# A change to a kernel

A Trainium2 kernel in raw Bass. Each change is traced through the code before it is run; then its result is given, and at the end why.

## The inputs

From the reference program:

~~~python
kernel_name = 'mk_adj_ffn_d1_adj_r2_f9a23a'
~~~

The reference program's inputs, by name, type and shape:

~~~text
x: float32 [64, 128, 128]
adj: int32 [128, 128]
L0_gnn_W: float32 [4, 128, 32]
L0_gnn_a: float32 [4, 64]
L0_ffn_Wr: float32 [128, 8]
L0_ffn_br: float32 [8]
L0_ffn_W1: float32 [8, 128, 256]
L0_ffn_b1: float32 [8, 256]
L0_ffn_W2: float32 [8, 256, 128]
L0_ffn_b2: float32 [8, 128]
L0_ffn_gamma: float32 [128]
L0_ffn_beta: float32 [128]
~~~

## The kernel

This version passes the check below. Parts that the changes do not touch are left out, as marked.

~~~python
from contextlib import ExitStack
import concourse.bass as bass
from concourse import mybir
F32 = mybir.dt.float32
BF16 = mybir.dt.bfloat16
U32 = mybir.dt.uint32
I32 = mybir.dt.int32
ALU = mybir.AluOpType
ACT = mybir.ActivationFunctionType
AX = mybir.AxisListType
P = 128
HEADS, HS = 4, 32
COLS = HS + 2
WHC = HEADS * COLS
AVS = 64
AVW = 128
PARTS = 3
GRP = 4
EPS = 1e-5
ALPHA = 0.2
MASK = -float(2 ** 53)
R_EJ, R_EI, R_HOT, R_MAX = 0, PARTS, 2 * PARTS, 2 * PARTS + PARTS * HEADS
def gat_moe_kernel(nc, x, adj, gat_w, gat_a, wr, br, w1, b1, w2, b2, gamma, beta,
                   ident_c, select_c, onehot_c, iota_c, ej_dram, em_dram, mix_dram, out):
    NB = x.shape[0]
    E, _, FF = w1.shape
    FC = FF // P
    GROUPS = NB // GRP
    HALF = NB // 2
    HG = GROUPS // 2
    HCOLS = HALF * HEADS
    CAP = float(-(-NB * P * 5 // (4 * E)))
    SLOTW = FF + FC
    MIX_LOTS = ((0, 2), (2, 4), (4, GROUPS))
    X_LOADS = ((0, 2 * GRP), (2 * GRP, HALF), (HALF, NB))
    with ExitStack() as ctx:
        def sb(name, shape, dt=F32):
            return ctx.enter_context(nc.sbuf_tensor(name, shape, dt))
        def sem(name):
            return ctx.enter_context(nc.semaphore(name))
        X = sb("X", [P, NB * P])
        WH = sb("WH", [P, NB * WHC + AVW - COLS])
        ROWS = sb("ROWS", [P, NB * 512], BF16)
        LX = sb("LX", [P, NB * P], BF16)
        LM = sb("LM", [P, NB * P], BF16)
        ident = sb("ident", [P, P])
        identb = sb("identb", [P, P], BF16)
        ident4 = sb("ident4", [P, 512], BF16)
        mask4 = sb("mask4", [P, 512], BF16)
        sel_ej = sb("sel_ej", [P, P], BF16)
        wx = sb("wx", [P, WHC])
        stats = sb("stats", [P, 2, GRP * 6])
        mv = sb("mv", [P, 2, GRP * 2])
        rstd = sb("rstd", [P, 2, GRP])
        mv2 = sb("mv2", [P, NB * 2])
        rstd2 = sb("rstd2", [P, NB])
        neg_half = sb("neg_half", [P, GRP])
        zero = sb("zero", [P, GRP])
        shift = sb("shift", [P, 2, GRP])
        slot_a = sb("slot_a", [P, 2, 512])
        slot_b = sb("slot_b", [P, 2, 512])
        mx = sb("mx", [P, NB * HEADS])
        res1 = sb("res1", [P, P])
        partsT = sb("partsT", [P, 2 * PARTS, P], BF16)
        lre = sb("lre", [P, 2, 512])
        dif = sb("dif", [P, 2, 512])
        prb = sb("prb", [P, 2, 512])
        rec = sb("rec", [P, 2, 2 * HEADS])
        hexp = sb("hexp", [P, 2, 512])
        elu = sb("elu", [P, 2, 512])
        zs = sb("zs", [P, 2, 512])
        zsum = sb("zsum", [P, NB])
        parts = elu[:, 0, 0:PARTS * P].bitcast(BF16).rearrange("p (n c) -> p n c", c=P)
        srow = zs[:, :, :].rearrange("p a b -> p (a b)")[:, 0:5 * P].rearrange("p (n c) -> p n c", c=P)
        onehotf, selectf = lre[:, 0, :], lre[:, 1, 0:P]
        abc, wa = dif[:, 0, 0:2 * P], dif[:, 1, 0:2 * P]
        onehot = prb[:, 0, 0:256].bitcast(BF16)
        adji, maskf = hexp[:, 0, 0:P].bitcast(I32), hexp[:, 1, 0:P]
        table_at = 0
        def table(words, rows=NB * 3 // 4):
            nonlocal table_at
            table_at += 2 * words
            assert table_at <= rows * 512
            return ROWS[:, table_at - 2 * words:table_at].bitcast(F32)
# ... lines 85 to 106 left out
        PS = ctx.enter_context(nc.psum_tensor("PS", [P, 8, 512], F32))
        ld_x = [sem(f"ld_x{n}") for n in range(len(X_LOADS))]
        ld_c, ld_adj, ld_w, ld_f = sem("ld_c"), sem("ld_adj"), sem("ld_w"), sem("ld_f")
# ... lines 110 to 117 left out
        a_stats, a_mv, a_rstd = sem("a_stats"), sem("a_mv"), sem("a_rstd")
        a_xn_v, a_xn_a, a_shift = sem("a_xn_v"), sem("a_xn_a"), sem("a_shift")
        a_xnT, a_xT, a_wh, a_kept = sem("a_xnT"), sem("a_xT"), sem("a_wh"), sem("a_kept")
        s_parts, s_turned, s_kept = sem("s_parts"), sem("s_turned"), sem("s_kept")
# ... lines 122 to 131 left out
        f_mv, f_rs, f_y, f_xb, f_o = (sem(f"f_{n}") for n in ("mv", "rs", "y", "xb", "o"))
        stored = [sem("stored0"), sem("stored1")]
        VB = GRP // 2
        VA = GRP - VB
        def wait(eng, s, n):
            if isinstance(n, int) and n <= 0:
                return
            eng.wait_ge(s, n)
        def wait_apart(eng, s, n):
            if not isinstance(n, int):
                eng.reg_alu(counts[eng], n - 1, 1, ALU.add)
                n = counts[eng]
                eng.wait_ge(setup_done, 1)
                eng.wait_ge(setup_done, 1)
            wait(eng, s, n)
        def groups(eng, step, lo, hi, peel, drain, between=None):
            for n in range(lo, lo + peel):
                step(n, n % 2)
            if between:
                between()
            with eng.Fori((lo + peel) // 2, hi // 2) as i:
                for q in range(2):
                    step(i * 2 + q, q)
            for n in range(hi, hi + drain):
                step(n, n % 2)
        def due(n, lo=0, hi=GROUPS):
            return not isinstance(n, int) or lo <= n < hi
        def last_groups(g):
            return isinstance(g, int) and g >= GROUPS - 2
        def at(n, width, count=1):
            return bass.ds(n * width, width * count)
        def batches(tile, b, count=GRP):
            return tile[:, at(b, P, count)]
        def experts(engine, at_token, count):
            _, values = nc.values_load_multi_w_load_instructions(
                ids[0:1, bass.ds(at_token, count)], engines=[engine], min_val=0, max_val=E - 1,
                skip_runtime_bounds_check_because="they are positions among the E columns that max_index found")
            return values
        def y_of(q, k, j):
            return PS[:, 4 + 2 * q + k // 2, ((k % 2) * 2 + j) * P:((k % 2) * 2 + j + 1) * P]
        def hid(k):
            return prb[:, k, :] if k < 2 else hexp[:, k - 2, :]
        def heads(tile, b, count, lo, hi):
            v = tile[:, at(b, WHC, count)].rearrange("p (n c) -> p n c", c=COLS)
            return v[:, :, lo:hi]
        counts = {e: e.alloc_register("count") for e in (nc.gpsimd, nc.vector)}
        block = ctx.enter_context(nc.Block())
        @block.sync
        def _(sp):
            for c, (b, e) in enumerate(X_LOADS):
                if c == 1:
                    sp.dma_start(wx[:, :].rearrange("p (h c) -> p h c", c=COLS)[:, :, 0:HS],
                                 gat_w.rearrange("h f d -> f h d")).then_inc(ld_w, 16)
                    sp.dma_start(abc[:, :], gat_a.rearrange("h d -> (h d)").partition_broadcast(P)).then_inc(ld_w, 16)
                    sp.dma_start(adji[:, :], adj).then_inc(ld_adj, 16)
                    sp.wait_ge(ld_c, 48)
                    sp.wait_ge(ld_w, 32)
                    sp.wait_ge(ld_adj, 16)
                sp.dma_start(X[:, b * P:e * P].rearrange("p (b f) -> p b f", f=P),
                             x[b:e].rearrange("b p f -> p b f")).then_inc(ld_x[c], 16)
            sp.wait_ge(zeroed_late, 1)
            for t in (LX, LM):
                sp.dma_start(t[:, :], ROWS[:, NB * 256:NB * 256 + NB * P]).then_inc(lx_zeroed, 16)
            sp.wait_ge(hot_cast, 1)
            sp.wait_ge(zeroed, 2)
            sp.wait_ge(lx_zeroed, 32)
            hot = onehot[R_HOT:R_MAX, :].unsqueeze(1).to_broadcast([R_MAX - R_HOT, NB, 512])
            sp.dma_start(ROWS[R_HOT:R_MAX, :].rearrange("p (b c) -> p b c", c=512), hot).then_inc(hot_laid, 16)
            rows = lambda t, r: t[r:r + PARTS, :].rearrange("p (b c) -> p b c", c=P)
            for dst, r in ((LX, R_EI), (LM, R_EI), (LM, R_MAX)):
                one = onehot[r:r + PARTS, 0:P].unsqueeze(1).to_broadcast([PARTS, NB, P])
                sp.dma_start(rows(dst, r), one).then_inc(hot_laid, 16)
            for c in range(2):
                rows = slice(c * HCOLS, (c + 1) * HCOLS)
                sp.wait_ge(s_kept, c + 1)
                sp.dma_start(ej_dram[:, rows, :].rearrange("p r t -> r p t"), partsT[:, 0:PARTS, :]).then_inc(ej_out, 16)
                sp.wait_ge(ej_out, 16 * (c + 1))
                sp.dma_start(ROWS[R_EJ:R_EI, c * HALF * 512:(c + 1) * HALF * 512],
                             ej_dram[:, rows, :].rearrange("p r t -> p (r t)")).then_inc(ej_rows[c], 16)
                for p, dst in ((p, t) for t in (LX, LM) for p in range(PARTS)):
                    r0 = R_HOT + HEADS * p
                    sp.dma_start(dst[r0:r0 + HEADS, c * HALF * P:(c + 1) * HALF * P].rearrange("h (b t) -> h b t", t=P),
# ... lines 214 to 244 left out
            def store(n, q):
                wait(sp, f_o, GRP * (n + 1))
                sp.dma_start(out[bass.ds(n * GRP, GRP)].rearrange("b p f -> p b f"),
                             elu[:, q, :].rearrange("p (b f) -> p b f", f=P)).then_inc(stored[q], 16)
            groups(sp, store, 0, GROUPS, 2, 0)
            for q in range(2):
                sp.wait_ge(stored[q], 16 * GROUPS // 2)
        @block.gpsimd
        def _(pool):
            as3 = lambda v: v.rearrange("p (b f) -> p b f", f=P)
            def inverse_std(n, q, done):
                nc.gpsimd.tensor_scalar(rstd[:, q, :], mv[:, q, 1:2 * GRP:2], EPS, None, ALU.add).then_inc(done, 1)
                wait(pool, done, 2 * n + 1)
                nc.gpsimd.tensor_tensor(rstd[:, q, :], rstd[:, q, :], neg_half[:, :], ALU.pow).then_inc(done, 1)
            def normalise(n, dst, mean, inv, done):
                wide = lambda v: v.unsqueeze(2).to_broadcast([P, GRP, P])
                nc.gpsimd.tensor_tensor(as3(dst), as3(batches(X, n * GRP)), wide(mean), ALU.subtract).then_inc(done, 1)
                wait_apart(pool, done, 2 * n + 1)
                nc.gpsimd.tensor_tensor(as3(dst), as3(dst), wide(inv), ALU.mult).then_inc(done, 1)
            rows32 = ROWS[:, :].bitcast(U32)
            nc.gpsimd.memset(neg_half[:, :], -0.5).then_inc(setup_done, 1)
            nc.gpsimd.memset(zero[:, :], 0.0).then_inc(zero_set, 1)
            pool.wait_ge(setup_done, 1)
            nc.gpsimd.memset(rows32[:, NB * 128:], 0).then_inc(zeroed_late, 1)
            def a_step(n, q):
                wait(pool, a_xn_v, VB * (n - 1))
                wait(pool, a_xn_a, VA * (n - 1))
                wait_apart(pool, a_mv, GRP * (n + 1))
                inverse_std(n, q, a_rstd)
                wait(pool, a_rstd, 2 * (n + 1))
                nc.gpsimd.tensor_tensor(shift[:, q, 0:VA], mv[:, q, 2 * VB:2 * GRP:2], rstd[:, q, VB:GRP],
                                        ALU.mult).then_inc(a_shift, 1)
                wait_apart(pool, a_shift, 2 * n + 1)
                nc.gpsimd.tensor_tensor(shift[:, q, 0:VA], zero[:, 0:VA], shift[:, q, 0:VA], ALU.subtract).then_inc(a_shift, 1)
            groups(pool, a_step, 0, GROUPS, 2, 0)
            def x_step(n, q):
# ... lines 281 to 288 left out
                if due(g):
                    wait(pool, x_rs, 2 * (g + 1))
                    if not last_groups(g):
                        wait_apart(pool, x_zt, g - 1)
                        normalise(g, zs[:, r, :], mv[:, r, 0:2 * GRP:2], rstd[:, r, :], x_z)
                    nc.gpsimd.tensor_copy(rstd2[:, at(g, GRP)], rstd[:, r, :]).then_inc(x_keep, 1)
            groups(pool, x_step, 0, GROUPS, 6, 5)
            def f_step(n, q):
                if due(n):
                    wait_apart(pool, f_r1, GRP * (n - 1))
                    if isinstance(n, int) and n == 0:
                        pool.wait_ge(x_el, GROUPS)
                        pool.wait_ge(ld_f, 16 * (8 + FC))
                    normalise(n, slot_a[:, q, :], mv2[:, at(n, 2 * GRP)].rearrange("p (b s) -> p b s", s=2)[:, :, 0],
                              rstd2[:, at(n, GRP)], f_z)
                    for c, (g, _) in enumerate(MIX_LOTS):
                        if isinstance(n, int) and n == g:
                            pool.wait_ge(mix_in[c], 16)
                    wait_apart(pool, f_z, 2 * (n + 1))
                    nc.gpsimd.tensor_tensor(slot_a[:, q, :], slot_a[:, q, :], batches(B2M, n * GRP), ALU.add).then_inc(f_zb, 1)
                    if isinstance(n, int) and n == MIX_LOTS[-1][0] - 1:
                        pool.wait_ge(mix_in[-1], 16)
                    wait_apart(pool, f_o, GRP * (n - 1))
                    nc.gpsimd.tensor_tensor(as3(lre[:, q, :]), as3(batches(X, n * GRP)),
                                            betab[:, :].unsqueeze(1).to_broadcast([P, GRP, P]), ALU.add).then_inc(f_xb, 1)
                if due(n - 1):
                    wait_apart(pool, f_mv, GRP * n)
                    inverse_std(n - 1, 1 - q, f_rs)
            groups(pool, f_step, 0, GROUPS, 4, 1)
        @block.vector
        def _(dve):
            linked = [0]
            def link(ins):
                linked[0] += 1
                ins.then_inc(chain, 1)
                dve.wait_ge(chain, linked[0])
            nc.vector.memset(ROWS[:, NB * 128:NB * 256].bitcast(U32), 0).then_inc(zeroed, 1)
            nc.vector.memset(ones[:, :], 1.0).then_inc(ones_set, 1)
            nc.vector.memset(WH[:, NB * WHC:], 0.0).then_inc(ones_set, 1)
            dve.wait_ge(ld_w, 32)
            wv = wx[:, :].rearrange("p (h c) -> p h c", c=COLS)
            av = abc[:, :].rearrange("p (h s d) -> p h s d", h=HEADS, s=2)
            tv = wa[:, :].rearrange("p (s h d) -> p s h d", s=2, h=HEADS)
            for s in range(2):
                link(nc.vector.tensor_tensor(tv[:, s], wv[:, :, 0:HS], av[:, :, s, :], ALU.mult))
                nc.vector.tensor_reduce(wv[:, :, HS + 1 - s:HS + 2 - s], tv[:, s], AX.X, ALU.add).then_inc(wx_ready, 1)
            dve.wait_ge(ld_c, 48)
            nc.vector.tensor_copy(identb[:, :], ident[:, :]).then_inc(consts, 1)
            nc.vector.tensor_copy(onehot[:, :], onehotf[:, :]).then_inc(hot_cast, 1)
            def scores_constants():
                nc.vector.tensor_copy(ident4[:, :].rearrange("p (r c) -> p r c", c=P),
                                      ident[:, :].unsqueeze(1).to_broadcast([P, 4, P])).then_inc(consts, 1)
                nc.vector.tensor_copy(sel_ej[:, :], selectf[:, :]).then_inc(consts, 1)
                dve.wait_ge(ld_adj, 16)
                link(nc.vector.tensor_copy(maskf[:, :], adji[:, :]))
                link(nc.vector.tensor_scalar(maskf[:, :], maskf[:, :], 0.0, MASK, ALU.is_le, ALU.mult))
                nc.vector.tensor_copy(mask4[:, :].rearrange("p (r c) -> p r c", c=P),
                                      maskf[:, :].unsqueeze(1).to_broadcast([P, 4, P])).then_inc(consts, 1)
            def group_stats(n, q, done, done_mv):
                wait(dve, done_mv, GRP * (n - 1))
                for k in range(GRP):
                    nc.vector.bn_stats(stats[:, q, 6 * k:6 * k + 6], batches(X, n * GRP + k, 1)).then_inc(done, 1)
            def group_mv(n, q, done, done_mv, used, uses):
                wait(dve, done, GRP * (n + 1))
                wait_apart(dve, used, uses)
                for k in range(GRP):
                    nc.vector.bn_aggr(mv[:, q, 2 * k:2 * k + 2], stats[:, q, 6 * k:6 * k + 6]).then_inc(done_mv, 1)
            def a_step(n, q):
                for c, (b, _) in enumerate(X_LOADS):
                    if isinstance(n, int) and n * GRP == b:
                        dve.wait_ge(ld_x[c], 16)
                if due(n):
                    group_stats(n, q, a_stats, a_mv)
                    group_mv(n, q, a_stats, a_mv, a_shift, 2 * (n - 1))
                if due(n - 1):
                    wait(dve, a_xnT, n - 2)
                    wait_apart(dve, a_rstd, 2 * n)
                    for k in range(VB):
                        nc.vector.tensor_scalar(slot_a[:, 1 - q, k * P:k * P + P], batches(X, (n - 1) * GRP + k, 1),
                                                mv[:, 1 - q, 2 * k:2 * k + 1], rstd[:, 1 - q, k:k + 1], ALU.subtract,
                                                ALU.mult).then_inc(a_xn_v, 1)
            def split(values, first):
                v3 = lambda v: v.rearrange("p (n o) -> p n o", o=1)
                link(nc.vector.tensor_copy(v3(parts[:, first, :]), values))
                link(nc.vector.tensor_tensor(v3(res1[:, :]), values, v3(parts[:, first, :]), ALU.subtract))
                link(nc.vector.tensor_copy(parts[:, first + 1, :], res1[:, :]))
                nc.vector.tensor_tensor(parts[:, first + 2, :], res1[:, :], parts[:, first + 1, :],
                                        ALU.subtract).then_inc(s_parts, 1)
            def ej_parts(c):
                dve.wait_ge(a_kept, GROUPS * (c + 1))
                if c:
                    dve.wait_ge(s_turned, c)
                ej = heads(WH, c * HALF, HALF, HS, HS + 1)
                split(ej, 0)
                dve.wait_ge(s_turned, c + 1)
                if c:
                    dve.wait_ge(ej_out, 16 * c)
                nc.vector.tensor_copy(partsT[:, 0:PARTS, :].rearrange("p a b -> p (a b)"),
                                      PS[:, 7, 0:PARTS * P // 2].bitcast(BF16)).then_inc(s_kept, 1)
                link(nc.vector.memset(ej, 1.0))
            groups(dve, a_step, 0, HG, 4, 0)
            groups(dve, a_step, HG, GROUPS, 4, 1, between=lambda: ej_parts(0))
            scores_constants()
            ej_parts(1)
            def t_step(n, q):
                for k in range(GRP):
                    b = n * GRP + k
                    wait(dve, t_ps, b + 1)
                    nc.vector.tensor_reduce(mx[:, at(b, HEADS)], PS[:, k, :].rearrange("p (h j) -> p h j", j=P),
                                            AX.X, ALU.max).then_inc(t_mx, 1)
            def em_parts(c):
                dve.wait_ge(t_mx, HALF * (c + 1))
                dve.wait_ge(s_turned, 2 + c)
                s3 = lambda v: v.rearrange("p (n o) -> p n o", o=1)
                mc = mx[:, c * HCOLS:(c + 1) * HCOLS]
                ei = heads(WH, c * HALF, HALF, HS + 1, HS + 2)
                top, lr, low, rmax, eir = (srow[:, n, :] for n in range(5))
                link(nc.vector.tensor_tensor(s3(top), s3(mc), ei, ALU.add))
                link(nc.vector.scalar_tensor_tensor(lr, top, 1 / ALPHA, top, ALU.mult, ALU.max))
                link(nc.vector.scalar_tensor_tensor(rmax, mc, MASK / 2, lr, ALU.is_ge, ALU.mult))
                link(nc.vector.tensor_scalar(low, mc, MASK / 2, -MASK, ALU.is_lt, ALU.mult))
                link(nc.vector.scalar_tensor_tensor(rmax, low, 1 / ALPHA - 1, rmax, ALU.mult, ALU.add))
                link(nc.vector.tensor_tensor(s3(eir), s3(low), ei, ALU.add))
                split(s3(eir), 0)
                dve.wait_ge(s_parts, 2 + 2 * c + 1)
                split(s3(rmax), PARTS)
            def em_keep(c):
                dve.wait_ge(s_turned, 2 + c + 1)
                dve.wait_ge(ej_out if c == 0 else em_out, 32 if c == 0 else 16)
                nc.vector.tensor_copy(partsT[:, :, :].rearrange("p a b -> p (a b)"),
                                      PS[:, 7, 0:PARTS * P].bitcast(BF16)).then_inc(s_kept, 1)
            groups(dve, t_step, 0, HG, 2, 0)
            em_parts(0)
            groups(dve, t_step, HG, GROUPS, 2, 0, between=lambda: em_keep(0))
            def pair(u, half, g, q):
                bank = 4 + half
                avp = PS[:, bank, :].rearrange("p (n c) -> p n c", c=AVS)
                wait(dve, x_av, 2 * u + 2)
                if not isinstance(u, int) or u >= 2:
                    wait(dve, x_hn, u - 1)
                nc.vector.reciprocal(rec[:, half, :].rearrange("p (n o) -> p n o", o=1), avp[:, :, HS:HS + 1]).then_inc(x_rec, 1)
# ... lines 430 to 432 left out
                nc.vector.tensor_tensor(
                    slot_a[:, q, half * 256:half * 256 + 256].rearrange("p (n d) -> p n d", d=HS), avp[:, :, 0:HS],
                    rec[:, half, :].unsqueeze(2).to_broadcast([P, 2 * HEADS, HS]), ALU.mult).then_inc(x_hn, 1)
            def normal_z(g, r):
                wait(dve, x_rs, 2 * (g + 1))
                wait(dve, x_zt, g - 1)
                for j in range(GRP):
                    ins = nc.vector.tensor_scalar(zs[:, r, j * P:j * P + P], batches(X, g * GRP + j, 1),
                                                  mv[:, r, 2 * j:2 * j + 1], rstd[:, r, j:j + 1],
                                                  ALU.subtract, ALU.mult)
                    if j >= GRP - 2:
                        ins.then_inc(x_z, 1)
            def b1_beside():
                dve.wait_ge(b1_turned, 1)
                nc.vector.tensor_copy(W1T.rearrange("p (e c) -> p e c", c=SLOTW)[:, :, FF:SLOTW],
                                      PS[:, 2, 0:E * FC].rearrange("p (e c) -> p e c", c=FC)).then_inc(b1_laid, 1)
            def x_step(n, q):
                for k in range(GRP):
# ... lines 451 to 459 left out
                    if k == 0 and due(n - 3, hi=GROUPS - 1):
                        g, r = n - 3, 1 - q
                        group_mv(g, r, x_st, x_mv, x_keep, g - 1)
                        wait(dve, x_mv, GRP * (g + 1))
                        nc.vector.tensor_copy(mv2[:, at(g, 2 * GRP)], mv[:, r, :]).then_inc(x_kmv, 1)
                    if k == 1 and due(n - 2):
                        g = n - 2
# ... lines 467 to 485 left out
                    if k == 3 and isinstance(n, int):
# ... lines 487 to 490 left out
                        if n == GROUPS + 1:
                            group_mv(n - 2, q, x_st, x_mv, x_keep, n - 3)
                            wait(dve, x_mv, GRP * (n - 1))
                            nc.vector.tensor_copy(mv2[:, at(n - 2, 2 * GRP)], mv[:, q, :]).then_inc(x_kmv, 1)
                            normal_z(n - 3, 1 - q)
                            b1_beside()
            groups(dve, x_step, 0, GROUPS, 6, 5)
            lg, e1, rw, el, ratio, over, sc, rs2, e2, rw2, top8, dd = (rt[:, n, :] for n in range(12))
            def norm_exp(dst, e, c):
                link(nc.vector.tensor_reduce(rc[:, c:c + 1], e, AX.X, ALU.add))
                link(nc.vector.reciprocal(rc[:, c + 1:c + 2], rc[:, c:c + 1]))
                link(nc.vector.tensor_scalar(dst, e, rc[:, c + 1:c + 2], None, ALU.mult))
            dve.wait_ge(r_mm, 1)
            link(nc.vector.scalar_tensor_tensor(lg, PS[0:NB, 0, 0:E], 1.0 / P, brb[:, :], ALU.mult, ALU.add))
            link(nc.vector.tensor_reduce(rc[:, 0:1], lg, AX.X, ALU.max))
            nc.vector.tensor_scalar(dd, lg, rc[:, 0:1], None, ALU.subtract).then_inc(r_sub, 1)
            dve.wait_ge(r_exp, 1)
            norm_exp(rw, e1, 1)
# ... lines 509 to 516 left out
            dve.wait_ge(r_exp, 1)
            nc.vector.tensor_scalar(dd, rs2, rc[:, 3:4], None, ALU.subtract).then_inc(r_sub, 1)
            dve.wait_ge(r_exp, 2)
            norm_exp(rw2, e2, 4)
            link(nc.vector.max(top8, rw2))
            nc.vector.max_index(topi[:, :], top8, rw2).then_inc(r_top, 1)
            nc.vector.tensor_tensor(rc[:, 6:7], top8[:, 1:2], top8[:, 0:1], ALU.subtract).then_inc(r_sub, 1)
            dve.wait_ge(r_top, 1)
            nc.vector.tensor_copy(topf[:, :], topi[:, 0:2]).then_inc(r_top, 1)
# ... lines 526 to 528 left out
            dve.wait_ge(r_exp, 3)
            link(nc.vector.tensor_scalar(rc[:, 8:9], rc[:, 7:8], 1.0, None, ALU.add))
            link(nc.vector.reciprocal(topw[:, 0:1], rc[:, 8:9]))
            nc.vector.tensor_tensor(topw[:, 1:2], topw[:, 0:1], rc[:, 7:8], ALU.mult).then_inc(r_top, 1)
            dve.wait_ge(r_top, 3)
            for j in range(2):
                link(nc.vector.tensor_scalar(chosen[:, j, :], iota[:, :], topf[:, j:j + 1], topw[:, j:j + 1],
                                             ALU.is_equal, ALU.mult))
            nc.vector.tensor_tensor(chosen[:, 2, :], chosen[:, 0, :], chosen[:, 1, :], ALU.add).then_inc(r_chosen, 1)
            dve.wait_ge(r_mm, 4)
            nc.vector.tensor_copy(wtok[:, :].rearrange("p (b j) -> p j b", j=2),
                                  PS[:, 5, 0:2 * NB].rearrange("p (j b) -> p j b", j=2)).then_inc(r_load, 1)
            dve.wait_ge(b2_mm, 1)
            nc.vector.tensor_copy(chosenT[:, :], PS[0:E, 6, 0:NB]).then_inc(r_chosenT, 1)
            dve.wait_ge(b2_mm, 2)
            nc.vector.tensor_copy(b2mix[:, :], PS[0:NB, 7, 0:P]).then_inc(b2_mixed, 1)
            dve.wait_ge(b1_laid, 1)
            dve.wait_ge(r_load, 2)
            def f_step(n, q):
                g, r = n - 1, 1 - q
                if due(g):
                    for half in range(2):
                        wait(dve, f_p, GRP * g + 2 * half + 2)
                        if half == 0:
                            wait(dve, f_zb, g + 1)
                        for k in (2 * half, 2 * half + 1):
                            nc.vector.scalar_tensor_tensor(zs[:, r, k * P:k * P + P], y_of(r, k, 0),
                                                           wtok[:, bass.ds((g * GRP + k) * 2, 1)],
                                                           slot_a[:, r, k * P:k * P + P], ALU.mult, ALU.add).then_inc(f_r1, 1)
                    wait(dve, f_r1, GRP * (g + 1))
                    for k in range(GRP):
                        nc.vector.scalar_tensor_tensor(slot_b[:, r, k * P:k * P + P], y_of(r, k, 1),
                                                       wtok[:, bass.ds((g * GRP + k) * 2 + 1, 1)],
                                                       zs[:, r, k * P:k * P + P], ALU.mult, ALU.add).then_inc(f_r, 1)
                if due(g - 1):
                    wait_apart(dve, f_rs, 2 * g)
                    for k in range(GRP):
                        nc.vector.scalar_tensor_tensor(dif[:, q, k * P:k * P + P], slot_b[:, q, k * P:k * P + P],
                                                       mv[:, q, 2 * k:2 * k + 1], gammab[:, :], ALU.subtract,
                                                       ALU.mult).then_inc(f_y, 1)
                if due(g):
                    wait(dve, f_r, GRP * (g + 1))
                    for k in range(GRP):
                        nc.vector.bn_stats(stats[:, r, 6 * k:6 * k + 6], slot_b[:, r, k * P:k * P + P]).then_inc(f_st, 1)
                if due(g - 1):
                    wait(dve, f_y, GRP * g)
                    wait(dve, f_xb, g)
                    if not isinstance(n, int):
                        dve.wait_ge(stored[q], g * 8 - 8 * (1 + q))
                    elif g >= 3:
                        dve.wait_ge(stored[q], g * 8 - 8 * (1 + q))
                    for k in range(GRP):
                        nc.vector.scalar_tensor_tensor(elu[:, q, k * P:k * P + P], dif[:, q, k * P:k * P + P],
                                                       rstd[:, q, k:k + 1], lre[:, q, k * P:k * P + P], ALU.mult,
                                                       ALU.add).then_inc(f_o, 1)
                if due(g):
                    wait_apart(dve, f_st, GRP * (g + 1))
                    for k in range(GRP):
                        nc.vector.bn_aggr(mv[:, r, 2 * k:2 * k + 2], stats[:, r, 6 * k:6 * k + 6]).then_inc(f_mv, 1)
            groups(dve, f_step, 0, GROUPS, 4, 2)
        @block.scalar
        def _(act):
            act.dma_start(ident[:, :], ident_c).then_inc(ld_c, 16)
            act.dma_start(selectf[:, :], select_c).then_inc(ld_c, 16)
            act.dma_start(onehotf[:, :], onehot_c).then_inc(ld_c, 16)
            nc.scalar.preload_act_table(ACT.Exp)
            act.wait_ge(zero_set, 1)
            nc.scalar.activation(ROWS[:, 0:NB * 128].bitcast(F32), zero[:, 0:1].to_broadcast([P, NB * 64]),
                                 ACT.Identity).then_inc(zeroed, 1)
            def a_step(n, q):
                if due(n):
                    for c, (b, _) in enumerate(X_LOADS):
                        if isinstance(n, int) and n * GRP == b:
                            act.wait_ge(ld_x[c], 16)
                    wait(act, a_shift, 2 * (n + 1))
                    wait(act, a_rstd, 2 * (n + 1))
                    wait(act, a_xnT, n - 1)
                    for k in range(VB, GRP):
                        nc.scalar.activation(slot_a[:, q, k * P:k * P + P], batches(X, n * GRP + k, 1), ACT.Identity,
                                             bias=shift[:, q, k - VB:k - VB + 1], scale=rstd[:, q, k:k + 1]
                                             ).then_inc(a_xn_a, 1)
                if due(n - 1):
                    wait(act, a_xnT, n)
                    wait(act, a_wh, n - 2)
                    nc.scalar.activation(slot_b[:, 1 - q, :], PS[:, 1 - q, :], ACT.Identity).then_inc(a_xT, 1)
# ... lines 614 to 652 left out
            def fetch(n, q, k):
                for j, e in enumerate(experts(mybir.EngineType.Activation, (n * GRP + k) * 2, 2)):
                    nc.scalar.activation(w1s[:, q, k, j, :], W1T[:, bass.ds(e * SLOTW, SLOTW)],
                                         ACT.Identity).then_inc(f_w, 1)
            for k in range(GRP):
                fetch(0, 0, k)
            def f_step(n, q):
                for k in range(GRP):
                    b = n * GRP + k
                    wait(act, f_h, b + 1)
                    wait(act, f_p, b - GRP + 1)
                    if k == 0:
                        wait(act, f_w, 2 * GRP * (n + 1))
                        wait(act, f_g, 4 * GRP * n)
                    for m in range(2 * FC):
                        j, c = m // FC, m % FC
                        nc.scalar.activation(hid(k)[:, m * P:m * P + P], PS[:, k, m * P:m * P + P],
                                             ACT.Gelu, bias=w1s[:, q, k, j, FF + c:FF + c + 1]).then_inc(f_g, 1)
                    if due(n + 1):
                        fetch(n + 1, 1 - q, k)
            groups(act, f_step, 0, GROUPS - 2, 4, 2)
        @block.tensor
        def _(pe):
            pe.wait_ge(ld_c, 48)
            pe.wait_ge(wx_ready, 2)
            def a_step(n, q):
                if due(n - 1):
                    wait(pe, a_xn_v, VB * n)
                    wait(pe, a_xn_a, VA * n)
                    wait(pe, a_xT, n - 2)
                    for k in range(GRP):
                        last = nc.tensor.transpose(PS[:, 1 - q, k * P:k * P + P], slot_a[:, 1 - q, k * P:k * P + P],
                                                   ident[:, :])
                    last.then_inc(a_xnT, 1)
                if due(n - 2):
                    g = n - 2
                    wait(pe, a_xT, g + 1)
                    wait(pe, a_kept, 2 * (g - 1))
                    for k in range(GRP):
                        last = nc.tensor.matmul(PS[:, 2 + 2 * q + k // 2, (k % 2) * WHC:(k % 2 + 1) * WHC],
                                                slot_b[:, q, k * P:k * P + P], wx[:, :], start=True, stop=True)
                    last.then_inc(a_wh, 1)
            def turn(count, parts_due, kept_due):
                pe.wait_ge(s_parts, parts_due)
                wait(pe, s_kept, kept_due)
                psb = PS[:, 7, :].bitcast(BF16)
                for p in range(count):
                    last = nc.tensor.transpose(psb[:, p * P:p * P + P], parts[:, p, :], identb[:, :])
                last.then_inc(s_turned, 1)
            groups(pe, a_step, 0, HG, 4, 0)
            pe.wait_ge(consts, 1)
            groups(pe, a_step, HG, GROUPS, 2, 2, between=lambda: turn(PARTS, 1, 0))
            turn(PARTS, 2, 1)
            def t_step(n, q):
                if isinstance(n, int) and n == 0:
                    pe.wait_ge(a_kept, 2 * GROUPS)
                    pe.wait_ge(hot_laid, 64)
                    pe.wait_ge(consts, 4)
                if isinstance(n, int) and n % HG == 0:
                    pe.wait_ge(ej_rows[n // HG], 16)
                for k in range(GRP):
                    b = n * GRP + k
                    wait(pe, t_mx, b - 3)
                    nc.tensor.matmul(PS[:, k, :], identb[:, :], mask4[:, :], start=True, stop=False)
                    nc.tensor.matmul(PS[:, k, :], sel_ej[:, :], ROWS[:, at(b, 512)],
                                     start=False, stop=True).then_inc(t_ps, 1)
            groups(pe, t_step, 0, HG, 2, 0)
            groups(pe, t_step, HG, GROUPS, 2, 0, between=lambda: turn(2 * PARTS, 4, 2))
            pe.wait_ge(ej_lx[0], 32 * PARTS)
            pe.wait_ge(em_rows[0], 16 * 2)
            pe.wait_ge(ones_set, 2)
            pe.wait_ge(t_mx, NB)
            def attend(b, k, half, bank):
                wait(pe, x_p, b + 1)
                for h in range(HEADS):
                    o = (half * HEADS + h) * AVS
                    w = min(AVW, 2 * HEADS * AVS - o)
                    v = WH[:, bass.ds(b * WHC + h * COLS, w)]
                    last = nc.tensor.matmul(PS[:, bank, o:o + w], prb[:, k % 2, h * P:h * P + P], v,
                                            start=True, stop=True)
                last.then_inc(x_av, 1)
            def turn_z(g, r):
                wait(pe, x_z, 2 * (g + 1))
                wait(pe, x_ze, GRP * (g - 1))
                for k in range(GRP):
                    last = nc.tensor.transpose(PS[:, 6 + r, k * P:k * P + P], zs[:, r, k * P:k * P + P], ident[:, :])
                last.then_inc(x_zt, 1)
            def x_step(n, q):
                if isinstance(n, int) and n == GROUPS + 1:
                    pe.wait_ge(x_d, NB)
                    pe.wait_ge(ld_f, 16 * (8 + FC))
                    nc.tensor.transpose(PS[:, 2, 0:E * FC], b1rows[:, :], ident[0:E * FC, 0:E * FC]).then_inc(b1_turned, 1)
                if isinstance(n, int) and n == 3:
                    pe.wait_ge(s_kept, 4)
                    pe.wait_ge(ej_lx[1], 32 * PARTS)
                    pe.wait_ge(em_rows[1], 16 * 2)
                for k in range(GRP):
                    b = n * GRP + k
                    if due(n):
                        wait(pe, x_l, b - 1)
                        nc.tensor.matmul(PS[:, k % 2, :], LX[:, at(b, P)], ROWS[:, at(b, 512)],
                                         start=True, stop=True).then_inc(x_ps, 1)
                        wait(pe, x_d, b - 1)
                        nc.tensor.matmul(PS[:, 2 + k % 2, :], mask4[:, 0:P], ident4[:, :], start=True, stop=False)
                        nc.tensor.matmul(PS[:, 2 + k % 2, :], LM[:, at(b, P)], ROWS[:, at(b, 512)],
                                         start=False, stop=True).then_inc(x_mp, 1)
                    if not isinstance(b, int) or 2 <= b < NB + 2:
                        if k == 0:
                            wait(pe, x_hn, 2 * n - 2)
                    if k == 2:
                        wait(pe, x_hn, 2 * n - 1 if due(n, hi=GROUPS + 1) else 2 * GROUPS)
                    if k == 2 and due(n - 4):
                        turn_z(n - 4, q)
                    if k == 1 and isinstance(n, int) and n == 1:
                        turn(2 * PARTS, 6, 3)
                    if not isinstance(b, int) or 2 <= b < NB + 2:
                        attend(b - 2, k, k % 2, 5 if k < 2 else 4)
            groups(pe, x_step, 0, GROUPS, 6, 5)
            pe.wait_ge(x_ze, NB)
            nc.tensor.matmul(PS[0:NB, 0, 0:E], zsum[:, :], wrt[:, :], start=True, stop=True).then_inc(r_mm, 1)
            pe.wait_ge(r_sub, 2)
            nc.tensor.matmul(PS[0:NB, 1, 0:E], ones[0:NB, 0:NB], rt[:, 2, :], start=True, stop=True).then_inc(r_mm, 1)
            pe.wait_ge(r_top, 2)
            for j in range(2):
                last = nc.tensor.matmul(PS[0:1, 3, j * NB:(j + 1) * NB], topf[:, j:j + 1], ident[0:NB, 0:NB],
                                        start=True, stop=True)
            last.then_inc(r_mm, 1)
            def spread_weights():
                pe.wait_ge(r_top, 3)
                for j in range(2):
                    last = nc.tensor.matmul(PS[:, 5, j * NB:(j + 1) * NB], topw[:, j:j + 1].to_broadcast([NB, P]),
                                            ident[0:NB, 0:NB], start=True, stop=True)
                last.then_inc(r_mm, 1)
            def turn_chosen():
                pe.wait_ge(r_chosen, 1)
                nc.tensor.transpose(PS[0:E, 6, 0:NB], chosen[:, 2, :], ident[0:NB, 0:NB]).then_inc(b2_mm, 1)
            def mix_b2():
                pe.wait_ge(r_chosenT, 1)
                nc.tensor.matmul(PS[0:NB, 7, 0:P], chosenT[:, :], b2f[:, :], start=True, stop=True).then_inc(b2_mm, 1)
            pe.wait_ge(r_load, 1)
            def f_step(n, q):
                for k in range(GRP):
                    if due(n):
                        b = n * GRP + k
                        if isinstance(n, int) and n == 0:
                            wait(pe, f_w, 2 * b + 2)
                        elif k % 2 == 0:
                            wait(pe, f_w, 2 * b + 4)
                        zt = WH[:, bass.ds(b * WHC, P)]
                        for m in range(2 * FC):
                            j, c = m // FC, m % FC
                            last = nc.tensor.matmul(PS[:, k, m * P:m * P + P], w1s[:, q, k, j, c * P:c * P + P], zt,
                                                    start=True, stop=True)
                        last.then_inc(f_h, 1)
                    if isinstance(n, int) and n == 0 and k < 3:
                        (spread_weights, turn_chosen, mix_b2)[k]()
                    if isinstance(n, int) and n == 1 and k == 0:
                        pe.wait_ge(r_load, 2)
                        pe.wait_ge(b2_mixed, 1)
                    g, r, kk = (n, q, k - 2) if k >= 2 else (n - 1, 1 - q, k + 2)
                    if due(g):
                        c = g * GRP + kk
                        if kk % 2 == 0:
                            chosen = experts(mybir.EngineType.PE, c * 2, 4)
                        if kk == 0:
                            wait(pe, f_r, GRP * (g - 1))
                        wait(pe, f_g, 4 * (c + 1))
                        for j in range(2):
                            e = chosen[2 * (kk % 2) + j]
                            o = y_of(r, kk, j)
                            for f in range(FC):
                                m = j * FC + f
                                last = nc.tensor.matmul(o, hid(kk)[:, m * P:m * P + P],
                                                        W2T[:, bass.ds(e * FC * P + f * P, P)],
                                                        start=f == 0, stop=f == FC - 1)
                        last.then_inc(f_p, 1)
            groups(pe, f_step, 0, GROUPS, 4, 1)
def constants(heads, parts, batches, experts):
    import numpy as np
    select = np.zeros((P, P), np.float32)
    select[R_EJ:R_EJ + parts] = 1
    onehot = np.zeros((P, heads * P), np.float32)
    onehot[R_EI:R_EI + parts] = 1
    onehot[R_MAX:R_MAX + parts] = -1
    for p in range(parts):
        for h in range(heads):
            onehot[R_HOT + heads * p + h, h * P:(h + 1) * P] = 1
    return {"c_ident": np.eye(P, dtype=np.float32), "c_select": select, "c_onehot": onehot,
            "c_iota": np.tile(np.arange(experts, dtype=np.float32), (batches, 1))}
_INS = ["x", "adj", "L0_gnn_W", "L0_gnn_a", "L0_ffn_Wr", "L0_ffn_br", "L0_ffn_W1", "L0_ffn_b1", "L0_ffn_W2",
        "L0_ffn_b2", "L0_ffn_gamma", "L0_ffn_beta"]
def kernel(**inputs):
# ... lines 845 to 850 left out
    for name in _INS:
        a = _np.ascontiguousarray(inputs[name])
        arrays[f"in_{name}"] = a
        args.append(nc.dram_tensor(f"in_{name}", a.shape, _mybir.dt.from_np(a.dtype), kind="ExternalInput").ap())
    for name, a in constants(HEADS, PARTS, inputs["x"].shape[0], inputs["L0_ffn_Wr"].shape[1]).items():
        arrays[name] = a
        args.append(nc.dram_tensor(name, a.shape, _mybir.dt.from_np(a.dtype), kind="ExternalInput").ap())
    nb = inputs["x"].shape[0]
    for name, shape, dt in (("ej_dram", (PARTS, nb * HEADS, P), BF16), ("em_dram", (2 * PARTS, nb * HEADS, P), BF16),
                            ("mix_dram", (nb, P), F32)):
        args.append(nc.dram_tensor(name, shape, dt, kind="Internal").ap())
    args.append(nc.dram_tensor("out_0", (nb, P, P), F32, kind="ExternalOutput").ap())
# ... lines 863 to 866 left out
~~~

## The check

Each version is built for the chip and then run in the instruction-level simulator with its race detector on. The run must end, and the outputs must be finite and agree with the reference within bounds. A version can fail by a data race, a semaphore race, a deadlock, NaN or inf, wrong values, a read of memory that it has not written, or a refusal by the build. The simulator fills memory that was never written with NaN and refuses most reads of bytes that still belong to an earlier tile.

## Change 1, to the kernel above

~~~diff
--- before.py
+++ after.py
@@ -60,7 +60,7 @@
         slot_a = sb("slot_a", [P, 2, 512])
         slot_b = sb("slot_b", [P, 2, 512])
         mx = sb("mx", [P, NB * HEADS])
-        res1 = sb("res1", [P, P])
+        res1 = sb("res1", [P, 2, P])
         partsT = sb("partsT", [P, 2 * PARTS, P], BF16)
         lre = sb("lre", [P, 2, 512])
         dif = sb("dif", [P, 2, 512])
@@ -184,9 +184,6 @@
                                  gat_w.rearrange("h f d -> f h d")).then_inc(ld_w, 16)
                     sp.dma_start(abc[:, :], gat_a.rearrange("h d -> (h d)").partition_broadcast(P)).then_inc(ld_w, 16)
                     sp.dma_start(adji[:, :], adj).then_inc(ld_adj, 16)
-                    sp.wait_ge(ld_c, 48)
-                    sp.wait_ge(ld_w, 32)
-                    sp.wait_ge(ld_adj, 16)
                 sp.dma_start(X[:, b * P:e * P].rearrange("p (b f) -> p b f", f=P),
                              x[b:e].rearrange("b p f -> p b f")).then_inc(ld_x[c], 16)
             sp.wait_ge(zeroed_late, 1)
@@ -357,29 +354,29 @@
                 for c, (b, _) in enumerate(X_LOADS):
                     if isinstance(n, int) and n * GRP == b:
                         dve.wait_ge(ld_x[c], 16)
+                if due(n - 2):
+                    wait(dve, a_xnT, n - 3)
+                    wait_apart(dve, a_rstd, 2 * (n - 1))
+                    for k in range(VB):
+                        nc.vector.tensor_scalar(slot_a[:, q, k * P:k * P + P], batches(X, (n - 2) * GRP + k, 1),
+                                                mv[:, q, 2 * k:2 * k + 1], rstd[:, q, k:k + 1], ALU.subtract,
+                                                ALU.mult).then_inc(a_xn_v, 1)
                 if due(n):
                     group_stats(n, q, a_stats, a_mv)
+                    wait(dve, a_xn_v, VB * (n - 1))
                     group_mv(n, q, a_stats, a_mv, a_shift, 2 * (n - 1))
-                if due(n - 1):
-                    wait(dve, a_xnT, n - 2)
-                    wait_apart(dve, a_rstd, 2 * n)
-                    for k in range(VB):
-                        nc.vector.tensor_scalar(slot_a[:, 1 - q, k * P:k * P + P], batches(X, (n - 1) * GRP + k, 1),
-                                                mv[:, 1 - q, 2 * k:2 * k + 1], rstd[:, 1 - q, k:k + 1], ALU.subtract,
-                                                ALU.mult).then_inc(a_xn_v, 1)
-            def split(values, first):
-                v3 = lambda v: v.rearrange("p (n o) -> p n o", o=1)
-                link(nc.vector.tensor_copy(v3(parts[:, first, :]), values))
-                link(nc.vector.tensor_tensor(v3(res1[:, :]), values, v3(parts[:, first, :]), ALU.subtract))
-                link(nc.vector.tensor_copy(parts[:, first + 1, :], res1[:, :]))
-                nc.vector.tensor_tensor(parts[:, first + 2, :], res1[:, :], parts[:, first + 1, :],
-                                        ALU.subtract).then_inc(s_parts, 1)
+            def split(values, rest, part):
+                link(nc.vector.tensor_copy(part(0), values))
+                link(nc.vector.tensor_tensor(rest, values, part(0), ALU.subtract))
+                link(nc.vector.tensor_copy(part(1), rest))
+                nc.vector.tensor_tensor(part(2), rest, part(1), ALU.subtract).then_inc(s_parts, 1)
             def ej_parts(c):
                 dve.wait_ge(a_kept, GROUPS * (c + 1))
                 if c:
                     dve.wait_ge(s_turned, c)
                 ej = heads(WH, c * HALF, HALF, HS, HS + 1)
-                split(ej, 0)
+                split(ej, res1[:, 0, :].rearrange("p (n o) -> p n o", o=1),
+                      lambda p: parts[:, p, :].rearrange("p (n o) -> p n o", o=1))
                 dve.wait_ge(s_turned, c + 1)
                 if c:
                     dve.wait_ge(ej_out, 16 * c)
@@ -387,7 +384,7 @@
                                       PS[:, 7, 0:PARTS * P // 2].bitcast(BF16)).then_inc(s_kept, 1)
                 link(nc.vector.memset(ej, 1.0))
             groups(dve, a_step, 0, HG, 4, 0)
-            groups(dve, a_step, HG, GROUPS, 4, 1, between=lambda: ej_parts(0))
+            groups(dve, a_step, HG, GROUPS, 4, 2, between=lambda: ej_parts(0))
             scores_constants()
             ej_parts(1)
             def t_step(n, q):
@@ -402,16 +399,15 @@
                 s3 = lambda v: v.rearrange("p (n o) -> p n o", o=1)
                 mc = mx[:, c * HCOLS:(c + 1) * HCOLS]
                 ei = heads(WH, c * HALF, HALF, HS + 1, HS + 2)
-                top, lr, low, rmax, eir = (srow[:, n, :] for n in range(5))
+                top, lr, low, eir, rmax = (srow[:, n, :] for n in range(5))
                 link(nc.vector.tensor_tensor(s3(top), s3(mc), ei, ALU.add))
                 link(nc.vector.scalar_tensor_tensor(lr, top, 1 / ALPHA, top, ALU.mult, ALU.max))
                 link(nc.vector.scalar_tensor_tensor(rmax, mc, MASK / 2, lr, ALU.is_ge, ALU.mult))
                 link(nc.vector.tensor_scalar(low, mc, MASK / 2, -MASK, ALU.is_lt, ALU.mult))
                 link(nc.vector.scalar_tensor_tensor(rmax, low, 1 / ALPHA - 1, rmax, ALU.mult, ALU.add))
                 link(nc.vector.tensor_tensor(s3(eir), s3(low), ei, ALU.add))
-                split(s3(eir), 0)
-                dve.wait_ge(s_parts, 2 + 2 * c + 1)
-                split(s3(rmax), PARTS)
+                by = parts[:, :, :].rearrange("p (v n) c -> p v n c", n=PARTS)
+                split(srow[:, 3:5, :], res1[:, :, :], lambda p: by[:, :, p, :])
             def em_keep(c):
                 dve.wait_ge(s_turned, 2 + c + 1)
                 dve.wait_ge(ej_out if c == 0 else em_out, 32 if c == 0 else 16)
@@ -546,6 +542,7 @@
             dve.wait_ge(r_load, 2)
             def f_step(n, q):
                 g, r = n - 1, 1 - q
+                last = isinstance(n, int) and n == GROUPS
                 if due(g):
                     for half in range(2):
                         wait(dve, f_p, GRP * g + 2 * half + 2)
@@ -570,7 +567,7 @@
                     wait(dve, f_r, GRP * (g + 1))
                     for k in range(GRP):
                         nc.vector.bn_stats(stats[:, r, 6 * k:6 * k + 6], slot_b[:, r, k * P:k * P + P]).then_inc(f_st, 1)
-                if due(g - 1):
+                def outputs():
                     wait(dve, f_y, GRP * g)
                     wait(dve, f_xb, g)
                     if not isinstance(n, int):
@@ -581,10 +578,14 @@
                         nc.vector.scalar_tensor_tensor(elu[:, q, k * P:k * P + P], dif[:, q, k * P:k * P + P],
                                                        rstd[:, q, k:k + 1], lre[:, q, k * P:k * P + P], ALU.mult,
                                                        ALU.add).then_inc(f_o, 1)
+                if due(g - 1) and not last:
+                    outputs()
                 if due(g):
                     wait_apart(dve, f_st, GRP * (g + 1))
                     for k in range(GRP):
                         nc.vector.bn_aggr(mv[:, r, 2 * k:2 * k + 2], stats[:, r, 6 * k:6 * k + 6]).then_inc(f_mv, 1)
+                if due(g - 1) and last:
+                    outputs()
             groups(dve, f_step, 0, GROUPS, 4, 2)
         @block.scalar
         def _(act):
@@ -717,7 +718,7 @@
                     nc.tensor.matmul(PS[:, k, :], sel_ej[:, :], ROWS[:, at(b, 512)],
                                      start=False, stop=True).then_inc(t_ps, 1)
             groups(pe, t_step, 0, HG, 2, 0)
-            groups(pe, t_step, HG, GROUPS, 2, 0, between=lambda: turn(2 * PARTS, 4, 2))
+            groups(pe, t_step, HG, GROUPS, 2, 0, between=lambda: turn(2 * PARTS, 3, 2))
             pe.wait_ge(ej_lx[0], 32 * PARTS)
             pe.wait_ge(em_rows[0], 16 * 2)
             pe.wait_ge(ones_set, 2)
@@ -764,7 +765,7 @@
                     if k == 2 and due(n - 4):
                         turn_z(n - 4, q)
                     if k == 1 and isinstance(n, int) and n == 1:
-                        turn(2 * PARTS, 6, 3)
+                        turn(2 * PARTS, 4, 3)
                     if not isinstance(b, int) or 2 <= b < NB + 2:
                         attend(b - 2, k, k % 2, 5 if k < 2 else 4)
             groups(pe, x_step, 0, GROUPS, 6, 5)
~~~

### Trace

1. Hunks in order.
 - `res1` becomes `[P, 2, P]`, 512 more bytes per partition.
 - SP loses three waits (`ld_c`, `ld_w`, `ld_adj`) ahead of the later `X` loads.
 - DVE `a_step` normalises group n-2 before the statistics of n. It touches `slot_a`, `mv`, `rstd`, `a_xn_v`, `a_xnT`, `a_rstd`, and the second call drains 2 instead of 1.
 - `split` takes views. `em_parts` splits `eir` and `rmax` together, and `srow` rows 3 and 4 swap.
 - DVE `f_step` moves the output block behind `bn_aggr` at n == GROUPS.
 - PE `turn` thresholds on `s_parts` go from 4 to 3 and from 6 to 4.

2. Sizes. `split(ej, ...)` covers HALF*HEADS columns and `res1` was P wide, so HALF = 32, NB = 64, GROUPS = 16, HG = 8, VB = VA = 2. `X_LOADS` start at groups 0, 2 and 8, and these n are all peeled integers. The printed buffers come to about 203 KiB with the growth. Lines 85 to 106 hold further allocations, so the total cannot be formed; 512 bytes is small.

3. Removed SP waits: did anything rely on SP having seen those loads? `wx` and `abc` are read by DVE behind `dve.wait_ge(ld_w, 32)`, the full sum of two DMAs. `ident` and `onehotf` sit behind `dve.wait_ge(ld_c, 48)` and PE's own `ld_c` wait, and `adji` behind `dve.wait_ge(ld_adj, 16)`. PE reads `wx` behind `wx_ready`. SP's later copy of `onehot` waits for `hot_cast`. The `X` loads write only `X`, each with its own semaphore. The Trainium skill's DMA page says one queue does not order DMAs and only the full increment shows landing; each reader has that full count, so the removal only lets loads overlap.

4. DVE `a_step`, first trips. n=0 and n=1: `due(n - 2)` is false, and the added `wait(dve, a_xn_v, VB * (n - 1))` has -2 and 0, skipped. n=2, q=0: `a_xnT` -1 is skipped, then `a_rstd` >= 2, which Pool gives with two increments for group 0. `slot_a[:,0]` is written from `mv[:,0]` and `rstd[:,0]`, the slots of group 0. Statistics of group 2 follow, then `a_xn_v` >= 2, then `bn_aggr` overwrites `mv[:,0]`. That count is exactly both normalisations of group 0 finishing, so the same-engine WAR is closed by a semaphore rather than by program order.

5. Middle trip, n=12 (dynamic, q=0). Normalise group 10: `a_xnT` >= 9 means groups 0 to 8 transposed, and group 8 was the last user of `slot_a[:,0]`. `a_rstd` >= 22 means Pool has finished group 10. `a_xn_v` >= 22 covers groups 0 to 10, `a_shift` >= 22 means Pool has finished reading `mv` of group 10. Pool's own rewrite of `rstd[:,0]` for 12 waits `a_xn_v` >= VB*11 = 22 and `a_xn_a` >= 22. Both readers of the old `rstd` on other engines are covered. `counts[dve]` is rewritten between two `wait_apart` calls, both on DVE's sequencer in order and with the same value here.

6. Does the extra lag close a cycle? ACT step n waits `a_shift` 2(n+1), given by Pool step n, which needs `a_mv` of n and `a_xn_v` for n-2, both made in DVE step n. ACT's copy of group n-1 needs PE's transpose of n-1, which needs DVE step n+1. DVE step n+1 first normalises n-1: it needs `a_rstd` 2n (Pool step n-1) and `a_xnT` n-2 (group n-3), neither dependent on that ACT copy. No cycle.

7. The seam at `ej_parts(0)`. It runs after DVE step 11, so groups 0 to 9 are normalised (`a_xn_v` = 20). PE reaches `turn` after steps 8 and 9: step 9 transposes group 8 (`a_xn_v` >= 18, met) and multiplies group 7. DVE step 11 itself needs `a_xnT` >= 8, made by PE step 8 before the turn, and `a_rstd` >= 20 from Pool step 9. `ej_parts(0)` needs `a_kept` >= 16, groups 0 to 7; the code that increments it is left out, but its printed input `a_wh` for group 7 comes from PE step 9 and the transpose PE needs for group 8 is available. The seam drains.

8. Last trips. n=16 normalises 14 with `a_rstd` >= 30, n=17 normalises 15 with `a_rstd` >= 32; `due(16)` is false so no statistics. All 32 `a_xn_v` increments appear, matching PE's last wait VB*16 at its step 16. Drain 2 is the right number.

9. `split`. `parts` is 384 fp32 viewed as 768 bf16, `[P, 6, 128]`. `by` is `[P, 2, 3, 128]`, so `by[:, :, p, :]` is `[P, 2, 128]`, element step 384: parts 0 to 2 take v=0 and parts 3 to 5 take v=1. `srow[:, 3:5, :]` gives `eir` as v=0 and `rmax` as v=1 after the unpacking was reordered. That matches the former `split(s3(eir), 0)` and `split(s3(rmax), PARTS)`, and thus the row meaning at `R_EI` and `R_MAX`. Shapes agree: values, `res1[:, :, :]` and part are all `[P, 2, 128]`. For `ej` all three are `[P, 128, 1]`. All are SBUF operands of DVE starting at partition 0.

10. Ordering inside: `rmax` and `eir` end in `link`, the first three operations of `split` are linked, and the last raises `s_parts`. The dropped wait on `s_parts` protected `res1` and there is no second split in the call now. Before the next write of `parts` or `res1`, `em_parts` waits `s_turned` 2+c, and PE's turn followed the previous `s_parts`. Counts: 1 and 2 from `ej`, then 3 and 4; PE's `turn(2 * PARTS, 3, 2)` and `turn(2 * PARTS, 4, 3)` meet them exactly. The call of `em_parts(1)` is in left-out lines of x_step.

11. `f_step` at n=16, q=0: g=15, r=1. `bn_aggr` for 15 writes `mv[:,1]` ahead of the outputs of 14, which read `dif[:,0]`, `rstd[:,0]`, `lre[:,0]`. Old readers of `mv[:,1]`: Pool for group 13, covered by `f_rs` >= 30; DVE's `dif` for 13, covered by `f_y` >= 56 waited in step 15, which still runs outputs in the old place.

12. Earlier `f_mv` lets Pool write `rstd[:,1]` for 15 sooner. Its last reader is the outputs of group 13, and Pool step 15 waited `f_o` >= 4*14 = 56, groups 0 to 13. Closed. At n=17 `last` is false, outputs of 15 run normally, and `f_o` still rises in group order for `store`. The moved block waits on `f_xb` 15, `f_y` 60 and `stored[0]`, none needing anything after it.

13. Weighing: no fault found on the printed lines. The riskiest new access is `bn_aggr` into `mv[:, q]` now that group n-2 is normalised in the same step; `wait(dve, a_xn_v, VB * (n - 1))` closes it. What remains is the unseen allocations and the unseen part of x_step. The forecast is that the version passes.

Verdict before the run: it passes the check (chance of passing: 88 in 100).

### Result

The version passed the check.

## Why change 1 passed

A near version failed with a data race:

~~~text
RaceCondition: Single-core race (core 0)
WRITE(mv) without proper synchronization with prior op READ(mv) which is DVE instruction #30, but this WRITE is only synchronized with DVE instructions through #29.
Prior Instruction I-643 : DVE TensorScalarPtr wait:S[a_rstd]>=2 out=[dt.float32@slot_a_set:[[1024, 128], [1, 128]]] in=[dt.float32@X_set:[[8192, 128], [1, 128]], dt.float32@mv_set:[[16, 128], [1, 1]], dt.float32@rstd_set:[[8, 128], [1, 1]]] op0=AluOpType.subtract reverse0=False op1=AluOpType.mult reverse1=False apply_transpose=False is_tensor_scalar_addr=False is_scalar_tensor_tensor=False is_tensor_tensor_scan=False negate_second_output=False  update:S[a_xn_v]++1
[cut]
~~~

From that version to this one:

~~~diff
--- before.py
+++ after.py
@@ -355,6 +355,4 @@
                     if isinstance(n, int) and n * GRP == b:
                         dve.wait_ge(ld_x[c], 16)
-                if due(n):
-                    group_stats(n, q, a_stats, a_mv)
                 if due(n - 2):
                     wait(dve, a_xnT, n - 3)
@@ -365,4 +363,6 @@
                                                 ALU.mult).then_inc(a_xn_v, 1)
                 if due(n):
+                    group_stats(n, q, a_stats, a_mv)
+                    wait(dve, a_xn_v, VB * (n - 1))
                     group_mv(n, q, a_stats, a_mv, a_shift, 2 * (n - 1))
             def split(values, rest, part):
~~~

The riskiest place is `mv`. Group n-2 is now normalised in the same DVE step in which `bn_aggr` refills its slot: at n=2 group 0 reads `mv[:, 0]`, then group 2 overwrites it. In this version `wait(dve, a_xn_v, VB * (n - 1))` asks for 2, which is both normalisations of group 0. `group_stats` also stands after the normalisation, so the `a_stats` wait in `group_mv` is met only by instructions issued after those reads.

The near version ran `group_stats` before the normalisation and had no `a_xn_v` wait. The message names a read of `mv` by the TensorScalarPtr with `a_rstd>=2` and `a_xn_v` (DVE #30), and a write synchronised only through #29. That fits a wait met by statistics issued ahead of the read. The writer is likely group 2's `bn_aggr`, which the cut message does not show. Either half of the repair alone was not run.

In the first kernel the normalisation came after `group_mv`, so the next step's statistics and their `a_stats` wait covered the read. The rule comes from the message: the checker wants a wait or an explicit drain that covers the earlier read, even on one engine. For the chip, the Trainium skill measures only same-engine read-after-write, not this order.

The trace in hindsight. The forecast was right. Step 4 decided it: `a_xn_v` >= 2 at n=2 covers both reads of `mv[:,0]`, the pair on which the near version failed; step 5 repeats it with 22 at n=12. Recounted: NB = 64, about 203 KiB printed, `a_xn_v` 32 at the end, `f_rs` 30, `f_y` 56, `f_o` 56. Step 4 credits the explicit wait alone; the place of `group_stats` behind the normalisation, with `a_stats`, is a second cover. Step 2 left the allocations, step 7 the increment of `a_kept` and step 10 the call of `em_parts(1)` to left-out lines; the pass settles those for the build and the simulator only.

To carry over. When a software-pipelined step delays a reader of a double-buffered slot into the step that refills it, check that a wait or an explicit drain ahead of the refill covers that reader, for instance a wait that counts increments made by that reader or by a later compute instruction of its engine, even when both run on the same engine.
